# A change to a kernel

A Trainium2 kernel in raw Bass. Each change is traced through the code before it is run; then its result is given, and at the end why.

## The inputs

From the reference program:

~~~python
kernel_name = 'mk_flamingo_gated_d1_seqx_r8_630d84'
~~~

The reference program's inputs, by name, type and shape:

~~~text
x: float32 [32, 64, 256]
ctx_2048: float32 [32, 64, 256]
mask_BxS2_bk0: bool [32, 64]
g_xattn: float32 [1]
g_ffn: float32 [1]
L0_ffn_router_w: float32 [256, 8]
L0_ffn_gate_w: float32 [8, 256, 512]
L0_ffn_up_w: float32 [8, 256, 512]
L0_ffn_down_w: float32 [8, 512, 256]
~~~

## The kernel

This version passes the check below. Parts that the changes do not touch are left out, as marked.

~~~python
from contextlib import ExitStack
import concourse.bass as bass
from concourse import mybir
from concourse.alu_op_type import AluOpType as ALU
F32 = mybir.dt.float32
F32R = mybir.dt.float32r
BF16 = mybir.dt.bfloat16
F16 = mybir.dt.float16
I32 = mybir.dt.int32
ACT = mybir.ActivationFunctionType
AX = mybir.AxisListType
P = 128
NEG = -1e30
EPS = 1e-5
ROUND = 1.5 * 2.0 ** 30
class Steps:
    def __init__(self, engine, sem):
        self.engine, self.sem, self.n = engine, sem, 0
    def mark(self, instruction):
        instruction.then_inc(self.sem, 1)
        self.n += 1
        return self.n
    def met(self, step):
        self.engine.wait_ge(self.sem, step)
    def done(self, instruction):
        self.met(self.mark(instruction))
def wait(engine, sem, value):
    if value > 0:
        engine.wait_ge(sem, value)
def gated_block(nc, x, ctx, ctx_t, mask, gates_in, router_w, gate_w, up_w, down_w, out):
    B, S, D = x.shape
    E, _, I = gate_w.shape
    TOK = B * S
    T = TOK // P
    PAIRS = T // 2
    KD, KI = D // P, I // P
    CAP = 2 * P + 32
    NB = 3
    ROWS = (P, P, CAP - 2 * P)
    BASE = NB * E
    OVER = 14
    SL = BASE + OVER
    FAR = 2048
    EARLY = 4
    T1 = 2 * EARLY
    X0, RS, NBIAS, ROWW = E, E + D, E + D + 1, E + D + 2
    COLS = D + 2
    PARTS = 3
    WM = KD * I
    RING, RAW, RC, XR = 3, 2, 3, 4
    WX = NB * P
    C0, CW, C1, SW = 0, P, P + 2 * E, 2 * P + 2 * E
# ... lines 53 to 57 left out
    table = nc.dram_tensor("rows_by_token", [TOK, COLS], F32).ap()
    table_v = table.rearrange("(t p) c -> p t c", p=P)
    gate_table = nc.dram_tensor("gate_by_token", [TOK, 1], F32).ap()
    gate_table_v = gate_table.rearrange("(t p) c -> p (t c)", p=P)
    def rows_on(w, e):
        return w[bass.ds(e, 1), :, :].rearrange("a (k p) n -> p (a k) n", p=P)
    with ExitStack() as stack:
        def sb(name, shape, dt=F32):
            return stack.enter_context(nc.sbuf_tensor(name, shape, dt))
        def pb(name, on, shape=(P, 512)):
            return on.enter_context(nc.psum_tensor(name, list(shape), F32))
        def sem(name):
            return stack.enter_context(nc.semaphore(name))
        def sems(*names):
            return [sem(n) for n in names]
# ... lines 73 to 75 left out
        ident = sb("ident", [P, P])
# ... lines 77 to 94 left out
        ctxT = sb("ctxT", [P, RC, KD, SW])
        nxc = sb("nxc", [P, 2, 2, D])
        xcT = sb("xcT", [P, KD, 2 * P])
        probs = sb("probs", [P, 2, P])
        probsT = sb("probsT", [P, 2, P])
        of = nxc[:, 0, 0, :]
# ... lines 101 to 185 left out
        ps_s = [pb(f"ps_s{n}", one) for n in range(2)]
        ps_p = pb("ps_p", one)
        ps_r = [pb(f"ps_r{n}", one) for n in range(2)]
        ps_w = pb("ps_w", one)
# ... lines 190 to 192 left out
        pf_g = [pb(f"pf_g{n}", stack) for n in range(2)]
        pf_u = [pb(f"pf_u{n}", stack) for n in range(2)]
        pf_y = pb("pf_y", stack, (P, 2, 512))
        def first_T(b):
            bank = (pf_y[:, 0, :], pf_y[:, 1, :], pf_x[:, 0, :])[b]
            return bank[:, 0:KD * P].rearrange("p (k t) -> p k t", k=KD)[:, :, 0:ROWS[b]]
        def down_to(e, b):
            if e + 1 == E:
                return (pf_y[:, 0, 0:D], pf_x[:, 0, 0:D], pf_y[:, 1, 0:D])[b]
            return pf_y[:, b // 2, (b % 2) * D:(b % 2 + 1) * D]
        x_in = [sem(f"x_in{k}") for k in range(PAIRS)]
        ctx_in = [sem(f"ctx_in{k}") for k in range(PAIRS)]
        ctxT_in = [sem(f"ctxT_in{k}") for k in range(PAIRS)]
# ... lines 206 to 215 left out
        (stats1_ready, rstd1_ready, nxc_ready, xT_done, xcT_ready, cw_done, cw_ready, scores_done,
         xw_ready, negmax_ready, exp_done, rec_ready, cs_ready, pT_done, pT_ready, readout_done, x2_done) = sems(
            "stats1_ready", "rstd1_ready", "nxc_ready", "xT_done", "xcT_ready", "cw_done", "cw_ready",
            "scores_done", "xw_ready", "negmax_ready", "exp_done", "rec_ready", "cs_ready", "pT_done", "pT_ready", "readout_done", "x2_done")
        last_exp, last_pT, last_pTr = sems("last_exp", "last_pT", "last_pTr")
        (mean2_done, rstd2_ready, z_ready, expz_done, rows_ready, onehot_ready, cum_ready, rank_done, near_ready,
# ... lines 222 to 237 left out
        def overflow_tiles(engine):
            engine.wait_ge(used_ready, 1)
            return engine.value_load(tiles_used[0:1, 0:1], min_val=0, max_val=OVER)
        def overflow(engine, used, before, body):
            with engine.If(used > 0):
                before()
                body(0)
                for j in range(1, OVER):
                    with engine.If(used > j):
                        body(j)
        @block.sync
        def _(sp):
            def load_x(k):
                sp.dma_start(row[:, 2 * k:2 * k + 2, X0:X0 + D], x_v[:, 2 * k:2 * k + 2, :]).then_inc(x_in[k], 16)
            def load_ctxT(k):
                wait(sp, scores_done, k - RC + 1)
                wait(sp, cw_done, k - RC + 1)
                for t, c in enumerate((C0, C1)):
                    sp.dma_start(ctxT[:, k % RC, :, c:c + P], ctx_t[k, :, :, t, :]).then_inc(ctxT_in[k], 16)
            def load_ctx(k):
                wait(sp, readout_done, 2 * (k - RC + 1))
                sp.dma_start(ctx_sb[:, k % RC, :, E:E + D], ctx_v[:, 2 * k:2 * k + 2, :]).then_inc(ctx_in[k], 16)
            def load_expert(e, which=(0, 1, 2)):
                for m in which:
                    wait(sp, wlo_ready, 3 * (e - RAW) + m + 1)
                    to = w_raw[:, e % RAW, m, :].rearrange("p (k n) -> p k n", k=(KD, KD, KI)[m])
                    sp.dma_start(to, rows_on((gate_w, up_w, down_w)[m], e)).then_inc(w_in[e % RAW][m], 16)
            def store_rows(n, t0, t1):
                sp.wait_ge(rows_ready, n + 1)
                sp.dma_start(table_v[:, t0:t1, :], row[:, t0:t1, X0:X0 + COLS]).then_inc(row_out[n], 16)
            load_x(0)
            load_ctxT(0)
            load_x(1)
            load_ctxT(1)
            load_ctx(0)
            load_x(2)
            load_ctx(1)
            load_ctxT(2)
            load_x(3)
            load_ctx(2)
            load_x(4)
            for k in range(RC, PAIRS):
                load_ctxT(k)
                if k + 2 < PAIRS:
                    load_x(k + 2)
                load_ctx(k)
            load_expert(0)
            store_rows(0, 0, T1)
            load_expert(1, (0,))
            store_rows(1, T1, T - 2)
            store_rows(2, T - 2, T)
            load_expert(1, (1,))
            sp.wait_ge(gathered[0][NB - 1], 16)
            load_expert(1, (2,))
            for e in range(RAW, E):
                load_expert(e)
            def first():
                sp.wait_ge(gates_split, 1)
                sp.dma_start(gate_table_v, gate[:, :], allow_slow_non_contiguous=True).then_inc(o_gates, 16)
                sp.wait_ge(o_expert, 1)
                sp.wait_ge(wlo_ready, 3 * E)
            def over_tile(j):
                e = sp.value_load(tile_expert[0:1, j:j + 1], min_val=0, max_val=E - 1)
                wait(sp, o_down, j)
                for m in range(3):
                    to = ow[:, m, :].rearrange("p (k n) -> p k n", k=(KD, KD, KI)[m])
                    sp.dma_start(to, rows_on((gate_w, up_w, down_w)[m], e)).then_inc(o_w, 16)
            overflow(sp, overflow_tiles(sp), first, over_tile)
            for s in range(2):
                sp.wait_ge(stored[s], 16 * NB * (E // 2))
        @block.gpsimd
        def _(pool):
            steps = Steps(pool, pool_steps)
            loose = dict(allow_small_or_imprecise_dtypes=True)
            pool.memset(ones_b[:, :], 1.0).then_inc(warm_ready, 1)
            pool.memset(ident[:, :], 0.0)
            pool.memset(pick[:, :, :], 0.0)
            pool.memset(ones_f[:, :], 1.0)
            pool.memset(bias[:, :], 0.0)
            pool.memset(any2[:, :], 0.0)
            steps.done(pool.memset(minus_half[:, :], -0.5))
            pool.affine_select(out=ident[:, :], in_=ident[:, :], compare_op=ALU.not_equal, fill=1.0,
                               base=0, pattern=[[-1, P]], channel_multiplier=1)
            halves = pick[:, :, :].rearrange("p k (b s) -> p k b s", b=2)
# ... lines 322 to 336 left out
            def rstd1(k):
                pool.wait_ge(stats1_ready, k + 1)
                wait(pool, exp_done, k - 3)
                wait(pool, rstd1_ready, k - 3)
                steps.done(pool.tensor_scalar(ve1[:, k % 4, :], mv1[:, k % 4, :, 1], EPS, None, ALU.add))
                pool.tensor_tensor(rs1[:, k % 4, :], ve1[:, k % 4, :], minus_half[:, 0:2], ALU.pow).then_inc(rstd1_ready, 1)
            def weights(k):
                if k == 0:
                    pool.wait_ge(coef_ready, 1)
                pool.wait_ge(rec_ready, k + 1)
                wait(pool, x2_done, 2 * (k - 1))
                pool.tensor_tensor(cs[:, k % 2, :], rec[:, k % 2, :], coef_x[:, 2 * k:2 * k + 2],
                                   ALU.mult).then_inc(cs_ready, 1)
            def rstd2(n, t0, t1):
                pool.wait_ge(mean2_done, t1 // 2)
                steps.done(pool.tensor_scalar(ve2[:, t0:t1], mv2[:, t0:t1, 1], EPS, None, ALU.add))
                pool.tensor_tensor(row[:, t0:t1, RS], ve2[:, t0:t1], minus_half[:, t0:t1], ALU.pow).then_inc(rstd2_ready, 1)
# ... lines 354 to 389 left out
            def gather(e):
                if e >= XR:
                    pool.wait_ge(y_ready, NB * (e - XR + 1))
                for b in range(NB):
                    n, at = ROWS[b], NB * e + b
                    pool.indirect_dma_start(
                        xg[0:n, e % XR, b, :], None, table,
                        bass.IndirectOffsetOnAxis(ap=slot_idx[0:n, at:at + 1], axis=0),
                        bounds_check=TOK - 1, oob_is_err=False).then_inc(gathered[e % XR][b], 16)
            def scatter(e):
                for b in range(NB):
                    n, at = ROWS[b], NB * e + b
                    pool.wait_ge(y_ready, NB * e + b + 1)
                    pool.indirect_dma_start(
                        out_v, bass.IndirectOffsetOnAxis(ap=slot_idx[0:n, at:at + 1], axis=0),
                        yo[0:n, e % 2, b, :], None, bounds_check=TOK - 1,
                        oob_is_err=False).then_inc(stored[e % 2], 16)
            for e in range(XR):
                gather(e)
            used = overflow_tiles(pool)
            for e in range(E - 1):
                scatter(e)
                if e + XR < E:
                    gather(e + XR)
            def first():
                pool.wait_ge(o_gates, 16)
                pool.wait_ge(o_idx, 1)
            def over_tile(j):
                at = slot_idx[:, BASE + j:BASE + j + 1]
                wait(pool, o_y, j)
                pool.indirect_dma_start(
                    ox[:, :], None, table, bass.IndirectOffsetOnAxis(ap=at, axis=0),
                    bounds_check=TOK - 1, oob_is_err=False).then_inc(o_x, 16)
                pool.indirect_dma_start(
# ... lines 424 to 427 left out
                    out_v, bass.IndirectOffsetOnAxis(ap=at, axis=0),
                    oy[:, :], None, bounds_check=TOK - 1, oob_is_err=False).then_inc(o_out, 16)
                pool.wait_ge(o_out, 16 * (j + 1))
            overflow(pool, used, first, over_tile)
            scatter(E - 1)
        @block.scalar
        def _(act):
            act_steps_done = Steps(act, act_steps).done
            act.dma_start(router[:, :, :], router_w.rearrange("(k p) e -> p k e", p=P)).then_inc(router_in, 16)
            act.dma_start(mask_sb[:, :], mask).then_inc(mask_in, 16)
            act.dma_start(gates[:, :], gates_in.partition_broadcast(P)).then_inc(gates_in_sem, 16)
            def centred(k):
                act.wait_ge(stats1_ready, k + 1)
                wait(act, xT_done, k - 1)
                for t in range(2):
                    i = act.activation(nxc[:, k % 2, t, :], row[:, 2 * k + t, X0:X0 + D], ACT.Identity,
                                       bias=mv1[:, k % 4, t, 0:1], scale=-1.0)
                i.then_inc(nxc_ready, 1)
            def evacuate_x(k):
                act.wait_ge(xT_done, k + 1)
                act.activation(xcT[:, :, :], ps_x[:, :, :], ACT.Copy, scale=-1.0 / D ** 0.5).then_inc(xcT_ready, 1)
            def context_logits(k):
                act.wait_ge(cw_done, k + 1)
                wait(act, readout_done, 2 * (k - RC + 1))
                act.activation(ctx_sb[:, k % RC, :, 0:E], ps_w[:, 0:2 * E].rearrange("p (t e) -> p t e", t=2),
                               ACT.Copy).then_inc(cw_ready, 1)
            def exponent(k):
                act.wait_ge(negmax_ready, k + 1)
                wait(act, pT_done, k)
                wait(act, x2_done, 2 * (k - 1))
                for t in range(2):
                    i = act.activation(probs[:, t, :], ps_s[k % 2][:, t * C1:t * C1 + P], ACT.Exp,
                                       bias=nmax[:, k % 2, t:t + 1], scale=rs1[:, k % 4, t:t + 1],
                                       accum_out=rsum[:, k % 2, t:t + 1])
                    if t == 0 and k + 1 == PAIRS:
                        i.then_inc(last_exp, 1)
                i.then_inc(exp_done, 1)
            def x_logits(k):
                act.activation(row[:, 2 * k:2 * k + 2, 0:E], ps_s[k % 2][:, CW:C1].rearrange("p (t e) -> p t e", t=2),
                               ACT.Copy, scale=D ** 0.5).then_inc(xw_ready, 1)
            def evacuate_p(k):
                act.wait_ge(pT_done, k + 1)
                wait(act, readout_done, 2 * k)
                act.activation(probsT[:, :, :], ps_p[:, 0:2 * P].rearrange("p (t m) -> p t m", t=2),
                               ACT.Copy).then_inc(pT_ready, 1)
            def evacuate_last_p():
                act.wait_ge(last_pT, 1)
                wait(act, readout_done, 2 * (PAIRS - 1))
                act.activation(probsT[:, 0, :], ps_p[:, 0:P], ACT.Copy).then_inc(last_pTr, 1)
                act.wait_ge(pT_done, PAIRS)
                act.activation(probsT[:, 1, :], ps_w[:, 0:P], ACT.Copy).then_inc(pT_ready, 1)
            def exp_logits(n, t0, t1):
                act.wait_ge(z_ready, n + 1)
                act.activation(sig[:, t0:t1, :], z[:, t0:t1, :], ACT.Exp).then_inc(expz_done, 1)
            def exp_last():
                act.wait_ge(rstd2_ready, 3)
                for t in (T - 2, T - 1):
                    i = act.activation(sig[:, t, :], row[:, t, 0:E], ACT.Exp, scale=row[:, t, RS:RS + 1])
                i.then_inc(expz_done, 1)
            def early_rows():
                act.wait_ge(near_ready, 1)
                for q in range(2):
                    t0, t1 = q * T1 // 2, (q + 1) * T1 // 2
                    for t in range(t0, t1):
                        i = act.activation(apart[:, t, :], iota_p[:, :], ACT.Square, bias=minus_b[:, t:t + 1])
                    act_steps_done(i)
                    act.activation(b_hot[:, t0:t1, :], apart[:, t0:t1, :], ACT.Relu, bias=1.0,
                                   scale=-1.0).then_inc(bhot_ready, 1)
            centred(0)
            act.wait_ge(gates_in_sem, 16)
            act.activation(tanhs[:, :], gates[:, :], ACT.Tanh).then_inc(tanh_ready, 1)
            evacuate_x(0)
            centred(1)
            context_logits(0)
            for k in range(PAIRS):
                exponent(k)
                if k + 1 == PAIRS:
                    evacuate_last_p()
                x_logits(k)
                if k + 1 < PAIRS:
                    evacuate_x(k + 1)
                    context_logits(k + 1)
                if k + 1 < PAIRS:
                    evacuate_p(k)
                if k == EARLY + 1:
                    exp_logits(0, 0, T1)
                if k + 2 < PAIRS:
                    centred(k + 2)
            def split_hi(e, m):
                act.wait_ge(w_in[e % RAW][m], 16 * (e // RAW + 1))
                wait(act, down_done, 2 * (e - RING + 1))
                act.activation(w_hi[:, e % RING, m, :], w_raw[:, e % RAW, m, :], ACT.Copy).then_inc(whi_ready, 1)
            def normalised(e, b):
                act.wait_ge(gathered[e % XR][b], 16 * (e // XR + 1))
                if b == 0 and e > 0:
                    act.wait_ge(fxT_done, NB + e - 1)
                r = xg[:, e % XR, b, :]
                i = act.activation(fx[:, b, :], r[:, 0:D], ACT.Identity, bias=r[:, D + 1:D + 2], scale=r[:, D:D + 1])
                i.then_inc(fx_ready, 1)
            def first_hi(b):
                act.wait_ge(fxT_done, b + 1)
                to = slice(b * P, b * P + ROWS[b])
                act.activation(fxT_hi[:, :, to], first_T(b), ACT.Copy).then_inc(xhi_ready, 1)
            def x_hi(e):
                act.wait_ge(fxT_done, NB + e)
                act.activation(fxT_hi[:, :, :], pf_x[:, :, 0:CAP], ACT.Copy).then_inc(xhi_ready, 1)
            def silu(n):
                act.wait_ge(g_done, n + 1)
                wait(act, h_ready, n - 1)
                act.activation(sl[:, n % 2, :], pf_g[n % 2][:, 0:CAP], ACT.Silu).then_inc(silu_done, 1)
            def h_hi(n):
                act.wait_ge(h_ready, n + 1)
                act.activation(hT_hi[:, n % KI, 0:CAP], h[:, n % 2, :], ACT.Copy).then_inc(hhi_ready, 1)
            split_hi(0, 0)
            split_hi(0, 1)
# ... lines 543 to 547 left out
            act.wait_ge(bhot_ready, 2)
            act.activation(b_hot_b[:, :, :], b_hot[:, :, :], ACT.Copy).then_inc(bhot_copied, 1)
            split_hi(0, 2)
            for b in range(NB):
                normalised(0, b)
                first_hi(b)
            def evacuate_y(e):
                act.wait_ge(down_done, 2 * e + 2)
                wait(act, back_done, e)
                act.activation(yT[:, :, :], pf_y[:, :, 0:CAP], ACT.Copy).then_inc(yT_ready, 1)
            for e in range(E):
                more = e + 1 < E
# ... lines 560 to 572 left out
            def over_tile(j):
                act.wait_ge(o_fxT, j + 1)
                act.activation(ofT[:, :, :], pf_x[:, :, 0:P], ACT.Copy).then_inc(o_xT, 1)
                act.wait_ge(o_gu, j + 1)
                act.activation(oh_[:, :], pf_g[0][:, :], ACT.Silu).then_inc(o_silu, 1)
                act.wait_ge(o_hT, j + 1)
                act.activation(ohT[:, :, :], pf_g[1][:, :].rearrange("p (k t) -> p k t", k=KI),
                               ACT.Copy).then_inc(o_hT_ready, 1)
            overflow(act, overflow_tiles(act), lambda: None, over_tile)
        @block.vector
        def _(dve):
            steps = Steps(dve, dve_steps)
            done, mark, met = steps.done, steps.mark, steps.met
            def stats1(k):
                dve.wait_ge(x_in[k], 16)
                wait(dve, stats1_ready, k - 1)
                for t in range(2):
                    i = mark(dve.bn_stats(bn1[:, k % 2, t, :], row[:, 2 * k + t, X0:X0 + D]))
                met(i)
                wait(dve, nxc_ready, k - 3)
                wait(dve, rstd1_ready, k - 3)
                dve.bn_aggr(mv1[:, k % 4, 0, :], bn1[:, k % 2, 0, :])
                dve.bn_aggr(mv1[:, k % 4, 1, :], bn1[:, k % 2, 1, :]).then_inc(stats1_ready, 1)
            def maximum(k):
                dve.wait_ge(scores_done, k + 1)
                done(dve.tensor_reduce(rmax[:, :], ps_s[k % 2][:, 0:2 * C1].rearrange("p (t m) -> p t m", t=2)[:, :, 0:P],
                                       axis=AX.X, op=ALU.max))
                dve.wait_ge(rstd1_ready, k + 1)
                wait(dve, exp_done, k - 1)
                dve.scalar_tensor_tensor(nmax[:, k % 2, :], rmax[:, :], -1.0, rs1[:, k % 4, :], ALU.mult,
                                         ALU.mult).then_inc(negmax_ready, 1)
            def inverse(k):
                dve.wait_ge(exp_done, k + 1)
                wait(dve, cs_ready, k - 1)
                dve.reciprocal(rec[:, k % 2, :], rsum[:, k % 2, :]).then_inc(rec_ready, 1)
            def second(k, t):
                dve.wait_ge(xw_ready, k + 1)
                dve.wait_ge(cs_ready, k + 1)
                dve.wait_ge(readout_done, 2 * k + t + 1)
                q = row[:, 2 * k + t, 0:E + D]
                dve.scalar_tensor_tensor(q, ps_r[t][:, 0:E + D], cs[:, k % 2, t:t + 1], q, ALU.mult,
                                         ALU.add).then_inc(x2_done, 1)
            def stats2(k, t):
                dve.wait_ge(x2_done, 2 * k + t + 1)
                wait(dve, mean2_done, k - 1)
                return mark(dve.bn_stats(bn2[:, k % 2, t, :], row[:, 2 * k + t, X0:X0 + D]))
            def mean2(k, stats):
                met(stats)
                for t in range(2):
                    i = dve.bn_aggr(mv2[:, 2 * k + t, :], bn2[:, k % 2, t, :])
                i.then_inc(mean2_done, 1)
            def logits(n, t0, t1):
                dve.wait_ge(rstd2_ready, n + 1)
                dve.tensor_tensor(z[:, t0:t1, :], row[:, t0:t1, 0:E],
                                  row[:, t0:t1, RS:RS + 1].to_broadcast([P, t1 - t0, E]), ALU.mult).then_inc(z_ready, 1)
            def offsets(n, t0, t1):
                dve.wait_ge(rstd2_ready, n + 1)
                dve.wait_ge(mean2_done, t1 // 2)
                dve.scalar_tensor_tensor(row[:, t0:t1, NBIAS], mv2[:, t0:t1, 0], -1.0, row[:, t0:t1, RS],
                                         ALU.mult, ALU.mult).then_inc(rows_ready, 1)
            tokens = lambda v, t0, t1: v[:, t0:t1].unsqueeze(2).to_broadcast([P, t1 - t0, E])
            twice = lambda v, t0, t1: v[:, t0:t1].unsqueeze(2).to_broadcast([P, t1 - t0, 2])
            def in_pairs(v, t0, t1, n):
                return v.rearrange("p (m a) -> p m a", a=2).unsqueeze(1).to_broadcast([P, t1 - t0, n // 2, 2])
            def by_token(v, t0, t1, n):
                return v[:, t0:t1, :].unsqueeze(2).to_broadcast([P, t1 - t0, n // 2, 2])
            def of_pairs(v):
                return v.rearrange("p t (m a) -> p t m a", a=2)
            def smallest(t0, t1):
                at = slice(t0, t1)
                done(dve.tensor_reduce(worst[:, at], sig[:, at, :], axis=AX.X, op=ALU.min))
                done(dve.tensor_scalar(worst[:, at], worst[:, at], 1.0, None, ALU.add))
                return mark(dve.scalar_tensor_tensor(route[:, at, :], sig[:, at, :], 1.0, tokens(worst, t0, t1),
                                                     ALU.add, ALU.is_equal))
            def among(t0, t1):
                in_row = lambda v: v.rearrange("p t e -> p (t e)")
                return mark(dve.tensor_tensor_scan(in_row(among_e[:, t0:t1, :]), in_row(restart[:, 0:t1 - t0, :]),
                                                   in_row(route[:, t0:t1, :]), 0.0, ALU.mult, ALU.add))
            def chosen(n, t0, t1):
                dve.scalar_tensor_tensor(onehot[n][:, :, :].rearrange("p e t -> p t e"), among_e[:, t0:t1, :], 1.0,
                                         route[:, t0:t1, :], ALU.is_equal, ALU.mult).then_inc(onehot_ready, 1)
# ... lines 654 to 666 left out
            def keys(t0, t1):
                return mark(dve.tensor_scalar(key2[:, t0:t1, :], twice(near, t0, t1), -ROUND, 1.0 / P, ALU.add, ALU.mult))
            def rows_hot(t0, t1):
                dve.tensor_tensor(of_pairs(b_hot[:, t0:t1, :]), in_pairs(iota_n[:, :], t0, t1, P),
                                  by_token(minus_b2, t0, t1, P), ALU.is_equal)
            def blocks_hot(t0, t1):
                return mark(dve.tensor_tensor(of_pairs(a_hot[:, t0:t1, :]),
                                              in_pairs(iota_a[:, :, :].rearrange("p e b -> p (e b)"), t0, t1, BASE),
                                              by_token(key2, t0, t1, BASE), ALU.is_equal))
            def blocks_valued(t0, t1):
                at = slice(t0, t1)
                dve.tensor_tensor(of_pairs(a_val[:, at, :]), of_pairs(a_hot[:, at, :]),
                                  by_token(token2, t0, t1, BASE), ALU.mult).then_inc(hot_ready, 1)
            stats1(0)
            dve.wait_ge(const_ready, 1)
            dve.wait_ge(mask_in, 16)
            done(dve.tensor_reduce(any_f[:, :], mask_sb[:, :].rearrange("b (t m) -> b t m", t=2), axis=AX.X, op=ALU.max))
            for t, c in enumerate((C0, C1)):
                i = dve.tensor_scalar(bias[0:2 * PAIRS, c:c + P], mask_sb[:, t * P:(t + 1) * P], any_f[:, t:t + 1], -NEG,
                                      ALU.subtract, ALU.mult)
            i.then_inc(bias_ready, 1)
            dve.tensor_copy(any2[0:2 * PAIRS, :], any_f[:, :]).then_inc(any_ready, 1)
            dve.wait_ge(wsum_done, 1)
            for r in range(RC):
                i = dve.scalar_tensor_tensor(ctxT[:, r, :, CW:C1], ps_b[:, 0:2 * E].unsqueeze(1).to_broadcast([P, KD, 2 * E]),
                                             1.0 / D, router[:, :, :], ALU.mult, ALU.subtract)
            i.then_inc(wt_ready, 1)
            stats1(1)
            dve.wait_ge(valid_done, 1)
            dve.wait_ge(tanh_ready, 1)
            dve.tensor_scalar(coef_x[:, :], ps_r[0][:, 0:T], tanhs[:, 0:1], None, ALU.mult).then_inc(coef_ready, 1)
            stats1(2)
            for k in range(PAIRS):
                maximum(k)
                if k == EARLY + 2:
                    dve.wait_ge(tables_ready, 1)
                    dve.wait_ge(expz_done, 1)
                    eq_at = smallest(0, T1)
                if k > 0:
                    for t in range(2):
                        second(k - 1, t)
                    for t in range(2):
                        last = stats2(k - 1, t)
                inverse(k)
                if k > 0:
                    mean2(k - 1, last)
                if k + 3 < PAIRS:
                    stats1(k + 3)
                if k == EARLY + 1:
                    logits(0, 0, T1)
# ... lines 717 to 764 left out
            def split_lo(e, m):
                dve.wait_ge(whi_ready, 3 * e + m + 1)
                s = e % RING
                dve.tensor_tensor(w_lo[:, s, m, :], w_raw[:, e % RAW, m, :], w_hi[:, s, m, :].bitcast(F32),
                                  ALU.subtract).then_inc(wlo_ready, 1)
            def first_lo(b):
                dve.wait_ge(xhi_ready, b + 1)
                to = slice(b * P, b * P + ROWS[b])
                dve.tensor_tensor(fxT_lo[:, :, to], first_T(b), fxT_hi[:, :, to].bitcast(F32),
                                  ALU.subtract).then_inc(xlo_ready, 1)
            def x_lo(e):
                dve.wait_ge(xhi_ready, NB + e)
                dve.tensor_tensor(fxT_lo[:, :, :], pf_x[:, :, 0:CAP], fxT_hi[:, :, :].bitcast(F32),
                                  ALU.subtract).then_inc(xlo_ready, 1)
            def product(n):
                dve.wait_ge(silu_done, n + 1)
                dve.wait_ge(u_done, n + 1)
                wait(dve, hhi_ready, n - 1)
                dve.tensor_tensor(h[:, n % 2, :], sl[:, n % 2, :], pf_u[n % 2][:, 0:CAP], ALU.mult).then_inc(h_ready, 1)
            def h_lo(n):
                dve.wait_ge(hhi_ready, n + 1)
                dve.tensor_tensor(hT_lo[:, n % KI, 0:CAP], h[:, n % 2, :], hT_hi[:, n % KI, 0:CAP].bitcast(F32),
                                  ALU.subtract).then_inc(hlo_ready, 1)
            def output(e, b):
                if e + 1 == E:
                    dve.wait_ge(down_done, 2 * e + b + 1)
                else:
                    dve.wait_ge(back_done, e + 1)
                if b == 0:
                    wait(dve, stored[e % 2], 16 * NB * (e // 2))
                n, r = ROWS[b], xg[:, e % XR, b, :]
                g = slot_gate[0:n, NB * e + b:NB * e + b + 1]
                dve.scalar_tensor_tensor(yo[0:n, e % 2, b, :], down_to(e, b)[0:n, :], g, r[0:n, 0:D],
                                         ALU.mult, ALU.add).then_inc(y_ready, 1)
# ... lines 799 to 833 left out
            def first():
                i = mark(dve.tensor_tensor(past[:, :, :], iota_t[:, :].unsqueeze(2).to_broadcast([1, OVER, E]),
                                           tend[0:1, :].unsqueeze(1).to_broadcast([1, OVER, E]), ALU.is_ge))
                j = mark(dve.tensor_tensor(tstart[:, :], tend[:, :], ntile[:, :], ALU.subtract))
                met(i)
                done(dve.tensor_reduce(past_n[:, :], past[:, :, :], axis=AX.X, op=ALU.add))
                dve.tensor_scalar(tile_expert[:, :], past_n[:, :], float(E - 1), None, ALU.min).then_inc(o_expert, 1)
                met(j)
                done(dve.scalar_tensor_tensor(shift[:, :], tstart[:, :], float(P), shift0[:, :], ALU.mult, ALU.add))
                for per_expert, per_token in ((shift, shift_t), (first0, first_t)):
                    for n, (t0, t1) in enumerate(parts):
                        done(dve.tensor_tensor(own[n][:, :, :], onehot[n][:, :, :],
                                               per_expert[:, :].unsqueeze(2).to_broadcast([P, E, t1 - t0]), ALU.mult))
                        done(dve.tensor_reduce(per_token[:, t0:t1], own[n][:, :, :].rearrange("p e t -> p t e"),
                                               axis=AX.X, op=ALU.add))
                done(dve.tensor_scalar(key[:, :], near[:, :], ROUND, None, ALU.subtract))
                i = mark(dve.tensor_tensor(first_t[:, :], pos[:, :], first_t[:, :], ALU.is_ge))
                done(dve.tensor_tensor(key_o[:, :], key[:, :], shift_t[:, :], ALU.add))
                met(i)
                done(dve.scalar_tensor_tensor(key_o[:, :], key_o[:, :], float(P), first_t[:, :], ALU.add, ALU.mult))
                for t in range(T):
                    for n, part in enumerate((in_tile[:, 0:1], tile_at[:, t:t + 1])):
                        i = dve.tensor_scalar(o_val[:, t, n, :], iota_o[:, :], key_o[:, t:t + 1], part,
                                              ALU.is_equal, ALU.mult)
                    i.then_inc(o_hot, 1)
                dve.wait_ge(o_slots, 1)
                done(dve.tensor_scalar(past_t[:, :], pf_g[0][:, 0:OVER], float(TOK), None, ALU.add))
                dve.tensor_tensor(slot_idx[:, BASE:SL], past_t[:, :], pf_g[0][:, OVER:2 * OVER], ALU.add).then_inc(o_idx, 1)
            def over_tile(j):
                dve.wait_ge(o_x, 32 * (j + 1))
                dve.tensor_scalar(of[:, :], ox[:, 0:D], ox[:, D:D + 1], ox[:, D + 1:D + 2],
                                  ALU.mult, ALU.add).then_inc(o_fx, 1)
                dve.wait_ge(o_silu, j + 1)
                dve.tensor_tensor(oh_[:, :], oh_[:, :], pf_u[0][:, :], ALU.mult).then_inc(o_h, 1)
                dve.wait_ge(o_down, j + 1)
                wait(dve, o_out, 16 * j)
                dve.scalar_tensor_tensor(oy[:, :], pf_y[:, 0, 0:D], og[:, 0:1], ox[:, 0:D],
                                         ALU.mult, ALU.add).then_inc(o_y, 1)
            overflow(dve, overflow_tiles(dve), first, over_tile)
        @block.tensor
        def _(pe):
            def transpose_x(k):
                pe.wait_ge(nxc_ready, k + 1)
                wait(pe, xcT_ready, k)
                for t in range(2):
                    for d in range(KD):
                        i = pe.transpose(ps_x[:, d, t * P:(t + 1) * P], nxc[:, k % 2, t, d * P:(d + 1) * P], ident[:, :])
                i.then_inc(xT_done, 1)
            def context_logits(k):
                pe.wait_ge(ctxT_in[k], 32)
                wait(pe, cw_ready, k)
                for t, c in enumerate((C0, C1)):
                    for d in range(KD):
                        i = pe.matmul(ps_w[:, t * E:(t + 1) * E], ctxT[:, k % RC, d, c:c + P],
                                      ctxT[:, k % RC, d, CW:CW + E], start=(d == 0), stop=(d == KD - 1))
                i.then_inc(cw_done, 1)
            def scores(k):
                wait(pe, exp_done, k - 1)
                wait(pe, xw_ready, k - 1)
                if k == 0:
                    pe.wait_ge(bias_ready, 1)
                pe.matmul(ps_s[k % 2][:, 0:SW], pick[:, k, :], bias[:, 0:SW], start=True, stop=False, skip_group_check=True)
                pe.wait_ge(xcT_ready, k + 1)
                for t in range(2):
                    at = slice(t * (P + E), (t + 1) * (P + E))
                    for d in range(KD):
                        i = pe.matmul(ps_s[k % 2][:, at], xcT[:, d, t * P:(t + 1) * P], ctxT[:, k % RC, d, at],
                                      start=False, stop=(t == 1 and d == KD - 1), skip_group_check=True)
                i.then_inc(scores_done, 1)
            def transpose_p(k):
                pe.wait_ge(exp_done, k + 1)
                wait(pe, pT_ready, k)
                for t in range(2):
                    i = pe.transpose(ps_p[:, t * P:(t + 1) * P], probs[:, t, :], ident[:, :])
                i.then_inc(pT_done, 1)
            def transpose_last_p():
                pe.wait_ge(last_exp, 1)
                pe.wait_ge(pT_ready, PAIRS - 1)
                pe.transpose(ps_p[:, 0:P], probs[:, 0, :], ident[:, :]).then_inc(last_pT, 1)
                pe.wait_ge(exp_done, PAIRS)
                pe.wait_ge(cw_ready, PAIRS)
                pe.transpose(ps_w[:, 0:P], probs[:, 1, :], ident[:, :]).then_inc(pT_done, 1)
            def readout(k):
                pe.wait_ge(ctx_in[k], 16)
                pe.wait_ge(cw_ready, k + 1)
                if k == 0:
                    pe.wait_ge(coef_ready, 1)
                for t in range(2):
                    if t == 0 and k + 1 == PAIRS:
                        pe.wait_ge(last_pTr, 1)
                    else:
                        pe.wait_ge(pT_ready, k + 1)
                    wait(pe, x2_done, 2 * k - 1 + t)
                    pe.matmul(ps_r[t][:, 0:E + D], probsT[:, t, :], ctx_sb[:, k % RC, t, :], start=True,
                              stop=True).then_inc(readout_done, 1)
            def busy(bank, n):
                for t in range(n):
                    pe.matmul(bank.rearrange("p (a m) -> p a m", a=4), ones_b[:, :],
                              ones_b[:, :].unsqueeze(1).to_broadcast([P, 4, P]), start=True, stop=True)
            pe.wait_ge(warm_ready, 1)
            busy(ps_s[1][:, :], 7)
            pe.wait_ge(const_ready, 1)
            pe.wait_ge(router_in, 16)
            for d in range(KD):
                i = pe.matmul(ps_b[:, 0:2 * E], ones_f[:, :], router[:, d, :], start=(d == 0), stop=(d == KD - 1))
            i.then_inc(wsum_done, 1)
            busy(ps_s[1][:, :], 3)
            transpose_x(0)
            pe.wait_ge(any_ready, 1)
            for k in range(PAIRS):
                i = pe.matmul(ps_r[0][:, 2 * k:2 * k + 2], pick[:, k, :], any2[:, :], start=True, stop=True)
            i.then_inc(valid_done, 1)
            busy(ps_s[1][:, :], 2)
            pe.wait_ge(wt_ready, 1)
            pe.wait_ge(ctxT_in[0], 32)
            scores(0)
            transpose_x(1)
            context_logits(0)
            context_logits(1)
            transpose_p(0)
            for k in range(1, PAIRS - 1):
                scores(k)
                readout(k - 1)
                transpose_x(k + 1)
                context_logits(k + 1)
                transpose_p(k)
            flat = lambda v: v[:, :, :].rearrange("p e t -> p (e t)")
            rest = T - T1
            early, late = ps_b[:, 0:E * T1], ps_x[:, 0, 0:E * rest]
            by_tile = late.rearrange("p (e t) -> p e t", t=rest)
            def early_ranks():
                pe.wait_ge(tables_ready, 1)
                pe.wait_ge(cum_ready, 1)
                pe.matmul(early, ones_b[:, :], far_b[:, :].unsqueeze(2).to_broadcast([P, E, T1]), start=True, stop=False)
                pe.matmul(early, ones_b[:, :], flat(upto), start=False, stop=False)
                pe.matmul(early, later_b[:, :], flat(onehot[0]), start=False, stop=True).then_inc(rank_done, 1)
            def base_of_late_ranks():
                pe.wait_ge(xcT_ready, PAIRS)
                pe.matmul(late, ones_b[:, :], far_b[:, :].unsqueeze(2).to_broadcast([P, E, rest]), start=True, stop=False,
                          skip_group_check=True)
                pe.matmul(late, ones_b[:, :], upto[:, :, T1 - 1:T1].to_broadcast([P, E, rest]), start=False, stop=False,
                          skip_group_check=True)
            def late_ranks():
                pe.wait_ge(onehot_ready, 2)
                for t in range(1, rest):
                    pe.matmul(by_tile[:, :, t:rest], ones_b[:, :],
                              onehot[1][:, :, t - 1:t].to_broadcast([P, E, rest - t]), start=False, stop=False,
                              skip_group_check=True)
                pe.matmul(late, tri_b[:, :], flat(onehot[1]), start=False, stop=True,
                          skip_group_check=True).then_inc(rank_done, 1)
            def early_slots():
                pe.wait_ge(hot_ready, 1)
                for t in range(T1):
                    pe.wait_ge(bhot_ready, 2 * t // T1 + 1)
                    pe.matmul(ps_b[:, 0:BASE], b_hot[:, t, :], a_val[:, t, :], start=(t == 0), stop=False)
            def late_slots():
                pe.wait_ge(hot_ready, 2)
                for t in range(T1, T):
                    i = pe.matmul(ps_b[:, 0:BASE], b_hot[:, t, :], a_val[:, t, :], start=False, stop=(t == T - 1))
                i.then_inc(slots_done, 1)
            def slot_gates():
                pe.wait_ge(gates_hot, 1)
                pe.wait_ge(bhot_copied, 1)
                for t in range(T):
                    i = pe.matmul(ps_r[1][:, 0:PARTS * BASE], b_hot_b[:, t, :],
                                  a_gate[:, t, :, :].rearrange("p a c -> p (a c)"), start=(t == 0), stop=(t == T - 1))
                i.then_inc(gates_done, 1)
            def all_totals():
                totals = ps_r[1][:, PARTS * BASE:PARTS * BASE + E]
                pe.matmul(totals, ones_b[:, :], upto[:, :, T1 - 1], start=True, stop=False)
                for t in range(rest):
                    i = pe.matmul(totals, ones_b[:, :], onehot[1][:, :, t], start=False, stop=(t == rest - 1))
                i.then_inc(total_done, 1)
            scores(PAIRS - 1)
            readout(PAIRS - 2)
            early_ranks()
            base_of_late_ranks()
            transpose_last_p()
            readout(PAIRS - 1)
            busy(pf_g[1][:, :], 20)
            late_ranks()
            busy(pf_g[1][:, :], 4)
            early_slots()
            busy(pf_g[1][:, :], 3)
            late_slots()
            all_totals()
            busy(pf_g[1][:, :], 10)
            slot_gates()
            busy(pf_g[1][:, :], 8)
            def first_x_t(b):
                pe.wait_ge(fx_ready, b + 1)
                bank = (pf_y[:, 0, :], pf_y[:, 1, :], pf_x[:, 0, :])[b]
                for k in range(KD):
                    i = pe.transpose(bank[:, k * P:(k + 1) * P], fx[:, b, k * P:(k + 1) * P], ident[:, :])
                i.then_inc(fxT_done, 1)
            def x_t(e):
                pe.wait_ge(xlo_ready, NB + e - 1)
                for b in range(NB):
                    pe.wait_ge(fx_ready, NB * e + b + 1)
                    for k in range(KD):
                        i = pe.transpose(pf_x[:, k, b * P:(b + 1) * P], fx[:, b, k * P:(k + 1) * P], ident[:, :])
                i.then_inc(fxT_done, 1)
            def half(bank, e, m, c, ready):
                for k in range(KD):
                    at = slice(k * I + c * P, k * I + (c + 1) * P)
                    hi, lo = w_hi[:, e % RING, m, at], w_lo[:, e % RING, m, at]
                    pe.matmul(bank[:, 0:CAP], hi, fxT_hi[:, k, :], start=(k == 0), stop=False)
                    pe.matmul(bank[:, 0:CAP], lo, fxT_hi[:, k, :], start=False, stop=False)
                    i = pe.matmul(bank[:, 0:CAP], hi, fxT_lo[:, k, :], start=False, stop=(k == KD - 1))
                i.then_inc(ready, 1)
# ... lines 1044 to 1056 left out
            def back(e):
                pe.wait_ge(yT_ready, e + 1)
                for b in range(NB):
                    for d in range(KD):
                        i = pe.transpose(down_to(e, b)[0:ROWS[b], d * P:(d + 1) * P],
                                         yT[:, d, b * P:b * P + ROWS[b]], ident[:, :])
                i.then_inc(back_done, 1)
            def last_down():
# ... lines 1065 to 1070 left out
                        pe.wait_ge(hlo_ready, KI * e + k + 1)
                        at = slice(k * D, (k + 1) * D)
                        hi, lo = w_hi[:, e % RING, 2, at], w_lo[:, e % RING, 2, at]
                        pe.matmul(y, hT_hi[:, k, t], hi, start=(k == 0), stop=False)
                        pe.matmul(y, hT_hi[:, k, t], lo, start=False, stop=False)
                        i = pe.matmul(y, hT_lo[:, k, t], hi, start=False, stop=(k == KI - 1))
                    i.then_inc(down_done, 1)
            for b in range(NB):
                first_x_t(b)
                busy(pf_g[1][:, :], 2)
            for e in range(E):
                pe.wait_ge(xlo_ready, NB + e)
                for c in range(KI):
                    n = KI * e + c
                    wait(pe, h_ready, n - 1)
                    if c == 0:
                        pe.wait_ge(wlo_ready, 3 * e + 1)
                    half(pf_g[n % 2], e, 0, c, g_done)
                    if n == 1:
                        pe.wait_ge(used_ready, 1)
# ... lines 1091 to 1100 left out
            def first():
                pe.wait_ge(h_ready, KI * E)
                for t in range(T):
                    pe.wait_ge(o_hot, t + 1)
                    i = pe.matmul(pf_g[0][:, 0:2 * OVER], b_hot_b[:, t, :], o_val[:, t, :, :].rearrange("p a c -> p (a c)"),
                                  start=(t == 0), stop=(t == T - 1))
                i.then_inc(o_slots, 1)
            def over_tile(j):
                pe.wait_ge(o_fx, j + 1)
                for k in range(KD):
                    i = pe.transpose(pf_x[:, k, 0:P], of[:, k * P:(k + 1) * P], ident[:, :])
                i.then_inc(o_fxT, 1)
                pe.wait_ge(o_xT, j + 1)
# ... lines 1114 to 1117 left out
                else:
                    pe.wait_ge(o_y, j)
                for m, bank in ((0, pf_g[0]), (1, pf_u[0])):
                    for k in range(KD):
                        i = pe.matmul(bank[:, :], ofT[:, k, :], ow[:, m, k * I:(k + 1) * I],
# ... lines 1123 to 1125 left out
                for k in range(KI):
                    i = pe.transpose(pf_g[1][:, k * P:(k + 1) * P], oh_[:, k * P:(k + 1) * P], ident[:, :])
                i.then_inc(o_hT, 1)
                pe.wait_ge(o_hT_ready, j + 1)
# ... lines 1130 to 1134 left out
_INS = ["x", "ctx_2048", "mask_BxS2_bk0", "g_xattn", "g_ffn", "L0_ffn_router_w", "L0_ffn_gate_w",
        "L0_ffn_up_w", "L0_ffn_down_w"]
def kernel(**inputs):
# ... lines 1138 to 1161 left out
    for name, v in laid_out.items():
        v = np.ascontiguousarray(v)
        arrays[f"in_{name}"] = v
        args.append(nc.dram_tensor(f"in_{name}", v.shape, mybir.dt.from_np(v.dtype), kind="ExternalInput").ap())
    out = nc.dram_tensor("out", given["x"].shape, F32, kind="ExternalOutput").ap()
# ... lines 1167 to 1170 left out
~~~

## The check

Each version is built for the chip and then run in the instruction-level simulator with its race detector on. The run must end, and the outputs must be finite and agree with the reference within bounds. A version can fail by a data race, a semaphore race, a deadlock, NaN or inf, wrong values, a read of memory that it has not written, or a refusal by the build. The simulator fills memory that was never written with NaN and refuses most reads of bytes that still belong to an earlier tile. The race detector takes semaphore waits and drains, with what follows from them, as order. Queue order serves between TensorE's matmuls and transposes, except in the row-tile case below; on another engine it does not order a compute instruction's write after an earlier compute instruction's read, whatever the distance. It also counts as data races, when nothing orders them, two engines on one PSUM bank and 32-partition quadrant, reads included; two matmuls from different row tiles of one tiling mode into one bank and quadrant; and two Pool instructions in which different Q7 cores both read or both write the same 16 partitions, the cores being counted from each operand's start partition. A wait on an engine's compute instruction covers its earlier compute instructions. Most reads of SBUF or PSUM bytes last written under another tensor's name are refused, padding included.

## Change 1, to the kernel above

~~~diff
--- before.py
+++ after.py
@@ -266,11 +266,10 @@
                 sp.wait_ge(rows_ready, n + 1)
                 sp.dma_start(table_v[:, t0:t1, :], row[:, t0:t1, X0:X0 + COLS]).then_inc(row_out[n], 16)
             load_x(0)
-            load_ctxT(0)
             load_x(1)
             load_ctxT(1)
+            load_x(2)
             load_ctx(0)
-            load_x(2)
             load_ctx(1)
             load_ctxT(2)
             load_x(3)
@@ -283,10 +282,9 @@
                 load_ctx(k)
             load_expert(0)
             store_rows(0, 0, T1)
-            load_expert(1, (0,))
             store_rows(1, T1, T - 2)
             store_rows(2, T - 2, T)
-            load_expert(1, (1,))
+            load_expert(1, (0, 1))
             sp.wait_ge(gathered[0][NB - 1], 16)
             load_expert(1, (2,))
             for e in range(RAW, E):
@@ -411,6 +409,7 @@
                 scatter(e)
                 if e + XR < E:
                     gather(e + XR)
+                pool.drain()
             def first():
                 pool.wait_ge(o_gates, 16)
                 pool.wait_ge(o_idx, 1)
@@ -434,6 +433,8 @@
         def _(act):
             act_steps_done = Steps(act, act_steps).done
             act.dma_start(router[:, :, :], router_w.rearrange("(k p) e -> p k e", p=P)).then_inc(router_in, 16)
+            for t, c in enumerate((C0, C1)):
+                act.dma_start(ctxT[:, 0, :, c:c + P], ctx_t[0, :, :, t, :]).then_inc(ctxT_in[0], 16)
             act.dma_start(mask_sb[:, :], mask).then_inc(mask_in, 16)
             act.dma_start(gates[:, :], gates_in.partition_broadcast(P)).then_inc(gates_in_sem, 16)
             def centred(k):
@@ -475,7 +476,7 @@
                 wait(act, readout_done, 2 * (PAIRS - 1))
                 act.activation(probsT[:, 0, :], ps_p[:, 0:P], ACT.Copy).then_inc(last_pTr, 1)
                 act.wait_ge(pT_done, PAIRS)
-                act.activation(probsT[:, 1, :], ps_w[:, 0:P], ACT.Copy).then_inc(pT_ready, 1)
+                act.activation(probsT[:, 1, :], ps_s[PAIRS % 2][:, 0:P], ACT.Copy).then_inc(pT_ready, 1)
             def exp_logits(n, t0, t1):
                 act.wait_ge(z_ready, n + 1)
                 act.activation(sig[:, t0:t1, :], z[:, t0:t1, :], ACT.Exp).then_inc(expz_done, 1)
@@ -498,15 +499,15 @@
             act.activation(tanhs[:, :], gates[:, :], ACT.Tanh).then_inc(tanh_ready, 1)
             evacuate_x(0)
             centred(1)
-            context_logits(0)
             for k in range(PAIRS):
                 exponent(k)
                 if k + 1 == PAIRS:
+                    context_logits(k)
                     evacuate_last_p()
                 x_logits(k)
                 if k + 1 < PAIRS:
                     evacuate_x(k + 1)
-                    context_logits(k + 1)
+                    context_logits(k)
                 if k + 1 < PAIRS:
                     evacuate_p(k)
                 if k == EARLY + 1:
@@ -695,9 +696,10 @@
             dve.wait_ge(valid_done, 1)
             dve.wait_ge(tanh_ready, 1)
             dve.tensor_scalar(coef_x[:, :], ps_r[0][:, 0:T], tanhs[:, 0:1], None, ALU.mult).then_inc(coef_ready, 1)
-            stats1(2)
             for k in range(PAIRS):
                 maximum(k)
+                if k == 0:
+                    stats1(2)
                 if k == EARLY + 2:
                     dve.wait_ge(tables_ready, 1)
                     dve.wait_ge(expz_done, 1)
@@ -880,7 +882,6 @@
                         i = pe.transpose(ps_x[:, d, t * P:(t + 1) * P], nxc[:, k % 2, t, d * P:(d + 1) * P], ident[:, :])
                 i.then_inc(xT_done, 1)
             def context_logits(k):
-                pe.wait_ge(ctxT_in[k], 32)
                 wait(pe, cw_ready, k)
                 for t, c in enumerate((C0, C1)):
                     for d in range(KD):
@@ -894,6 +895,7 @@
                     pe.wait_ge(bias_ready, 1)
                 pe.matmul(ps_s[k % 2][:, 0:SW], pick[:, k, :], bias[:, 0:SW], start=True, stop=False, skip_group_check=True)
                 pe.wait_ge(xcT_ready, k + 1)
+                pe.wait_ge(ctxT_in[k], 32)
                 for t in range(2):
                     at = slice(t * (P + E), (t + 1) * (P + E))
                     for d in range(KD):
@@ -911,8 +913,8 @@
                 pe.wait_ge(pT_ready, PAIRS - 1)
                 pe.transpose(ps_p[:, 0:P], probs[:, 0, :], ident[:, :]).then_inc(last_pT, 1)
                 pe.wait_ge(exp_done, PAIRS)
-                pe.wait_ge(cw_ready, PAIRS)
-                pe.transpose(ps_w[:, 0:P], probs[:, 1, :], ident[:, :]).then_inc(pT_done, 1)
+                pe.wait_ge(xw_ready, PAIRS - 1)
+                pe.transpose(ps_s[PAIRS % 2][:, 0:P], probs[:, 1, :], ident[:, :]).then_inc(pT_done, 1)
             def readout(k):
                 pe.wait_ge(ctx_in[k], 16)
                 pe.wait_ge(cw_ready, k + 1)
@@ -931,31 +933,29 @@
                     pe.matmul(bank.rearrange("p (a m) -> p a m", a=4), ones_b[:, :],
                               ones_b[:, :].unsqueeze(1).to_broadcast([P, 4, P]), start=True, stop=True)
             pe.wait_ge(warm_ready, 1)
-            busy(ps_s[1][:, :], 7)
+            busy(ps_s[1][:, :], 9)
             pe.wait_ge(const_ready, 1)
             pe.wait_ge(router_in, 16)
             for d in range(KD):
                 i = pe.matmul(ps_b[:, 0:2 * E], ones_f[:, :], router[:, d, :], start=(d == 0), stop=(d == KD - 1))
             i.then_inc(wsum_done, 1)
-            busy(ps_s[1][:, :], 3)
             transpose_x(0)
             pe.wait_ge(any_ready, 1)
             for k in range(PAIRS):
                 i = pe.matmul(ps_r[0][:, 2 * k:2 * k + 2], pick[:, k, :], any2[:, :], start=True, stop=True)
             i.then_inc(valid_done, 1)
-            busy(ps_s[1][:, :], 2)
             pe.wait_ge(wt_ready, 1)
-            pe.wait_ge(ctxT_in[0], 32)
             scores(0)
             transpose_x(1)
             context_logits(0)
-            context_logits(1)
+            busy(ps_s[1][:, :], 3)
             transpose_p(0)
+            busy(ps_s[1][:, :], 2)
             for k in range(1, PAIRS - 1):
                 scores(k)
                 readout(k - 1)
                 transpose_x(k + 1)
-                context_logits(k + 1)
+                context_logits(k)
                 transpose_p(k)
             flat = lambda v: v[:, :, :].rearrange("p e t -> p (e t)")
             rest = T - T1
@@ -1008,13 +1008,14 @@
             readout(PAIRS - 2)
             early_ranks()
             base_of_late_ranks()
+            context_logits(PAIRS - 1)
             transpose_last_p()
             readout(PAIRS - 1)
             busy(pf_g[1][:, :], 20)
             late_ranks()
             busy(pf_g[1][:, :], 4)
             early_slots()
-            busy(pf_g[1][:, :], 3)
+            busy(pf_g[1][:, :], 2)
             late_slots()
             all_totals()
             busy(pf_g[1][:, :], 10)
@@ -1077,7 +1078,7 @@
                     i.then_inc(down_done, 1)
             for b in range(NB):
                 first_x_t(b)
-                busy(pf_g[1][:, :], 2)
+                busy(pf_g[1][:, :], (6, 4, 3)[b])
             for e in range(E):
                 pe.wait_ge(xlo_ready, NB + e)
                 for c in range(KI):
~~~

### Trace

**Step 1. The diff, hunk by hunk.**
- SP start: `load_ctxT(0)` goes; `load_x(2)` moves ahead of `load_ctx(0)`.
- SP end: `load_expert(1, (0,))` moves behind `store_rows(2, ...)`, merged into `(0, 1)`.
- Pool: `pool.drain()` at the end of each scatter/gather trip.
- ACT start: two DMAs into `ctxT[:, 0]`, each adding 16 to `ctxT_in[0]`.
- ACT `evacuate_last_p`: second source becomes `ps_s[PAIRS % 2]` instead of `ps_w`.
- ACT loop: `context_logits` runs one pair later; the last goes between `exponent` and `evacuate_last_p`.
- DVE: `stats1(2)` moves behind `maximum(0)`.
- PE `context_logits`: the `ctxT_in` wait goes. `scores`: it gains that wait. `transpose_last_p`: bank `ps_s[PAIRS % 2]`, wait `xw_ready >= PAIRS - 1`.
- PE order: `busy` counts change, two go behind `context_logits(0)` and `transpose_p(0)`; `context_logits(k)` replaces `k + 1`; `context_logits(PAIRS - 1)` precedes `transpose_last_p`.

**Step 2. ctxT slot 0 from ACT.** Columns are 0:P and C1:C1+P. DVE writes only CW:C1, that is P:P+2E, so the bytes are disjoint. Does the count still add up? Two DMAs of 16 give 32, and `pe.wait_ge(ctxT_in[0], 32)` needs every increment, so no partial sum can pass. SP no longer touches this semaphore, since its loop starts at RC = 3. SP's `load_ctxT(3)` reuses slot 0 after `scores_done >= 1` and `cw_done >= 1`; `scores(0)` had itself waited for 32. The Trainium skill's DMA page lets an ACT-issued plain copy run through HWDGE, so the issue is legal.

**Step 3. The dropped wait in `context_logits`.** Is any call ahead of `scores` of the same k? k=0: `scores(0)`, `transpose_x(1)`, `context_logits(0)`. k=1: `scores(1)` then `context_logits(1)`. Last: `scores(PAIRS - 1)` comes well before `context_logits(PAIRS - 1)`. Each PE read is therefore behind `pe.wait_ge(ctxT_in[k], 32)`. The mask matmul before that wait reads only `pick` and `bias`. The CW columns are covered by `wt_ready`, waited before `scores(0)`.

**Step 4. Overwriting ctxT slots.** `load_ctxT(k)` waits `cw_done >= k-2`, which is `context_logits(k-3)`, and `scores_done >= k-2`. Both readers of the slot are included. At k=4: `cw_done >= 2` comes from PE trip 1, before trip 4 needs the data. SP's preceding `load_ctx(3)` needs `readout_done >= 2`, met in PE trip 1. No circle there.

**Step 5. Loop progress, k=0.** DVE does `stats1(0)`, `stats1(1)`, coef, then `maximum(0)`, which needs `scores_done >= 1` and `rstd1_ready >= 1`. PE `scores(0)` needs `xcT_ready >= 1`, from ACT after `centred(0)`. None of these needs `stats1(2)`. ACT: `exponent(0)`, `x_logits(0)`, `evacuate_x(1)` (xT_done 2, from `transpose_x(1)`, fed by `centred(1)`), `context_logits(0)` (cw_done 1), `evacuate_p(0)` (pT_done 1), `centred(2)` (stats1_ready 3, now from behind `maximum(0)`). The Pool calls of `rstd1` are in left-out lines; `rstd1(0)` depends on stats 0 alone, and the rstd1_ready counts need its calls in order.

**Step 6. Middle trip k=3.** PE: `scores(3)` needs exp_done 2, xw_ready 2, xcT_ready 4; `readout(2)` needs cw_ready 3, pT_ready 3, x2_done 3 and 4; `transpose_x(4)` needs nxc_ready 5, from `centred(4)` at the end of ACT trip 2; `context_logits(3)` needs cw_ready 3; `transpose_p(3)` needs exp_done 4. ACT trip 3 needs negmax 4, pT_done 3, x2_done 4, then xT_done 5, cw_done 4 and pT_done 4, in the order PE produces them. x2_done 4 comes from `second(1, ...)` in DVE trip 2, whose `readout_done >= 4` is from PE trip 2. It advances.

**Step 7. ps_w and ctx_sb.** PE rewrites `ps_w` after `cw_ready >= k`, so after ACT's read of the previous pair. ACT's write to `ctx_sb[:, k % RC, :, 0:E]` waits `readout_done >= 2*(k-2)`, the slot's old reader; the DMA fills E:E+D. `readout(k)` waits `cw_ready >= k + 1`.

**Step 8. WAR pairs that leaned on order.** `xcT`: `evacuate_x(k+1)` waits xT_done k+2, and `transpose_x(k+1)` follows `scores(k)`. `bn1` slot 0 in `stats1(2)`: `wait(dve, stats1_ready, 1)`. `rmax` in `maximum(1)`: scores_done 2 needs xcT_ready 2, behind ACT's wait on negmax 1. All have a semaphore path.

**Step 9. The tail.** PE: `scores(PAIRS-1)`, `readout(PAIRS-2)` (cw_ready PAIRS-1, from ACT trip PAIRS-2), `early_ranks`, base, then `context_logits(PAIRS-1)`. Could `cum_ready` depend on ACT work now blocked behind `context_logits(PAIRS-1)`? Formerly ACT blocked at the same place, after `exponent(PAIRS-1)`, on `last_pT`, which PE issues after `early_ranks`. Nothing beyond it can have fed `cum_ready`. `xcT_ready >= PAIRS` comes one ACT trip earlier. Then cw_done PAIRS frees ACT, and `last_exp` is already signalled. The final `readout` gets cw_ready PAIRS.

**Step 10. The new bank.** PAIRS % 2 equals (PAIRS-2) % 2, so the transpose overwrites pair PAIRS-2's scores, while `x_logits(PAIRS-1)` reads the other bank. Old readers: `maximum` through negmax, `exponent` through exp_done, `x_logits(PAIRS-2)` through `xw_ready >= PAIRS - 1`. ACT reads after `pT_done >= PAIRS` (PAIRS-1 loop transposes plus one). The shape is 128 fp32 columns, within one bank. Does a later `pf_*` tensor on the same physical bank collide? The allocation is partly left out, but PE waits `pT_ready >= PAIRS` in `readout(PAIRS-1)` before any `pf_*` write, and that covers the new read too.

**Step 11. The busy calls.** `busy(ps_s[1], ...)` after `context_logits(0)` and `transpose_p(0)` precedes `scores(1)`, which starts with start=True. No other engine touches `ps_s[1]` before scores_done 2. The `pf_g[1]` calls only change in count, and operands stay the same.

**Step 12. SP experts and drain.** Could `split_hi(1, 0)` on ACT block what rows_ready needs? `split_lo` waits whi_ready by count, so `(0, 2)` comes first, and that is printed after the `bhot_ready` wait and before `normalised(0, b)`, which needs the stored rows. `load_expert(1, ...)` has no positive wait for m = 0, 1. The drain only waits for earlier Pool work; a DMA itself waits on no semaphore, as the Trainium skill's DMA page says. No circle forms.

**Step 13. Weighing.** No fault was found. The riskiest new access is the transpose into `ps_s[PAIRS % 2]`, closed by `pe.wait_ge(xw_ready, PAIRS - 1)` with `exp_done`. Some doubt stays over views in left-out lines. The forecast is a pass.

Verdict before the run: it passes the check (chance of passing: 87 in 100).

### Result

The version passed the check.

## Why change 1 passed

A near version failed with a data race:

~~~text
RaceCondition: Single-core race (core 0)
READ(ctxT) without proper synchronization with prior op WRITE(ctxT) that updates ctxT_in1 to 16, but this READ only waited on ctxT_in1 >= 0. The prior op is SDMA packets on HWDGE queue of SP (qSPDynamicHW) engines 0,1,2,3,4,5,6,7,8,9,10,11,12,13,14,15 (#2 on engine 0).
Prior Instruction I-54 :  SP DMACopy out=[dt.float32@ctxT_set+544:[[1632, 128], [272, 2], [1, 128]]] in=[dt.float32@in_ctx_t_set+65536:[[256, 256], [1, 1], [1, 128]]] queue=qSPDynamicHW mode=Copy oob_is_err=True cce_op=AluOpType.bypass single_packet=False ant_dge_precooked=False  update:S[ctxT_in1]+=16
[cut]
~~~

From that version to this one:

~~~diff
--- before.py
+++ after.py
@@ -883,5 +883,4 @@
                 i.then_inc(xT_done, 1)
             def context_logits(k):
-                pe.wait_ge(ctxT_in[k], 32)
                 wait(pe, cw_ready, k)
                 for t, c in enumerate((C0, C1)):
@@ -897,4 +896,5 @@
                 pe.matmul(ps_s[k % 2][:, 0:SW], pick[:, k, :], bias[:, 0:SW], start=True, stop=False, skip_group_check=True)
                 pe.wait_ge(xcT_ready, k + 1)
+                pe.wait_ge(ctxT_in[k], 32)
                 for t in range(2):
                     at = slice(t * (P + E), (t + 1) * (P + E))
@@ -946,5 +946,4 @@
             i.then_inc(valid_done, 1)
             pe.wait_ge(wt_ready, 1)
-            pe.wait_ge(ctxT_in[0], 32)
             scores(0)
             transpose_x(1)
~~~

The easiest place to break was the wait on the `ctxT` DMAs. In the old order `context_logits(k + 1)` ran one trip ahead, so its `pe.wait_ge(ctxT_in[k], 32)` also covered the later `scores`. Change 1 puts `context_logits(k)` behind `scores(k)`, which makes `scores` the first reader of the slot. It now carries `pe.wait_ge(ctxT_in[k], 32)` itself, ahead of its reads of `ctxT[:, k % RC, d, at]`; that wait then also covers `context_logits`, which comes later on PE.

The near version kept the wait in `context_logits` and one `pe.wait_ge(ctxT_in[0], 32)` before `scores(0)`. Nothing on PE thus waited for `ctxT_in[1]` before `scores(1)`. The message says so: "only waited on ctxT_in1 >= 0". Its prior op, I-54, writes at `ctxT_set+544`. The printed strides give SW = 272 and KD = 2, so 544 is slot 1, columns C0, the first DMA of `load_ctxT(1)`. The reader's instruction is cut; it is likely a `scores(1)` matmul.

The rule comes from the code and the message: the first reader in PE order must wait for both DMAs, 32 in all. The DMA page of the Trainium skill adds that only the full count means that the data has landed.

The trace in hindsight. The forecast was right. Step 3 decided it: it lists k=0, k=1 and the last pair, and finds `scores` ahead of `context_logits` each time, behind the moved wait. Step 2 counts 16 + 16 = 32 for slot 0, which agrees with the code. No step's conclusion is found false. Step 10 miscounts only in its wording: the loop holds PAIRS - 2 calls of `transpose_p`, and `transpose_p(0)` stands before it, so the total of PAIRS is right. Step 5 rested partly on the left-out calls of `rstd1`, step 9 on the left-out source of `cum_ready`, step 10 on the left-out allocation scopes, and step 12 on the left-out calls of `split_lo`. The pass settles those doubts for the simulator: no deadlock and no bank conflict in the tail. It settles nothing about the chip.

To carry over. When two consumers of a DMA-filled buffer swap order on an engine, check that the wait for the full DMA count stands before the new first reader for every trip, not only for the first.
